# Causal attention with relative position bias, then a two-expert feed-forward with LayerNorm

A Trainium2 kernel in raw Bass, and a series of changes to it. Each change is traced through the code, then its result is given.

The kernel runs two blocks of hand-synchronised engine programs. The attention block loops over four batches. PE transposes and projects `x_in`, Pool and Vector split queries and keys into three bf16 parts, and Sync stacks them by DMA into two buffers of `q_st` and `k_st`. Per unit of four heads, PE writes scores into three PSUM slots, Vector adds `bias_t` near the diagonal, ACT takes the exponential and PE accumulates into `o_ps`, whose row sums later normalise `y_t`. The feed-forward block loops over eight 512-token tiles with projection, LayerNorm, a gate and three hidden networks, and counting semaphores order each producer and consumer.

## The inputs

The reference program's inputs, by name, type and shape:

~~~text
L0_attn_x: float32 [4, 1024, 256]
L0_attn_W_attn: float32 [768, 256]
L0_attn_b_attn: float32 [768]
L0_attn_W_proj: float32 [256, 256]
L0_attn_b_proj: float32 [256]
L0_attn_rel_emb: float32 [32, 16]
L0_ffn_gate_w: float32 [2, 256]
L0_ffn_w1: float32 [2, 256, 1024]
L0_ffn_b1: float32 [2, 1024]
L0_ffn_w2: float32 [2, 1024, 256]
L0_ffn_b2: float32 [2, 256]
L0_ffn_sw1: float32 [256, 1024]
L0_ffn_sb1: float32 [1024]
L0_ffn_sw2: float32 [1024, 256]
L0_ffn_sb2: float32 [256]
~~~

## The kernel

This version passes the check below.

~~~python
from contextlib import ExitStack
import numpy as np
import concourse.bass as bass
from concourse import mybir
F32 = mybir.dt.float32
F32R = mybir.dt.float32r
BF16 = mybir.dt.bfloat16
ALU = mybir.AluOpType
ACT = mybir.ActivationFunctionType
AX = mybir.AxisListType
P = 128
B, T, C = 4, 1024, 256
H, D = 16, 16
HID = 1024
E = 2
KC = C // P
TT = 512
NB = TT // P
TILES = B * T // TT
TPB = T // TT
HC = HID // P
UH = 4
UNITS = H // UH
KB = T // P
BUCKETS = 32
WIN = 2 * P
NPART = 3
STACK = 2 * NPART * D
GUARD = 3
KROWS = STACK + GUARD
EPS = 1e-5
MASKED = -1.0e30
STEPS = []
for half in range(TPB):
    whole, cut = [], []
    for j in range(KB):
        first = P * j - TT * half
        if first <= 0:
            whole.append((j, 0, TT))
        elif first < TT:
            cut.append((j, first, TT - first))
    STEPS += [(half, [(j, q, w, 0)]) for j, q, w in whole]
    a, b_, c = cut
    STEPS += [(half, [(a[0], a[1], a[2], 0), (c[0], c[1], c[2], a[2])]), (half, [(b_[0], b_[1], b_[2], 0)])]
NSTEP = len(STEPS)
HALF_END = [sum(s[0] <= half for s in STEPS) for half in range(TPB)]
PAIRS = UH // 2
SLOTS = 3
PBUFS = 4
def near(step):
    half, blocks = step
    out = []
    for j, q, w, col in blocks:
        first = TT * half + q - P * j
        if first < WIN:
            out.append((col, min(w, WIN - first), first))
    return out
NEAR_STEPS = [s for s in range(NSTEP) if near(STEPS[s])]
def bucket_rows():
    x = np.arange(3 * P) - P
    rp = np.maximum(x, 0)
    exact = BUCKETS // 2
    with np.errstate(divide="ignore"):
        large = exact + (np.log(rp.astype(np.float32) / np.float32(exact) + np.float32(1e-10))
                         / np.float32(np.log(128 / exact)) * np.float32(BUCKETS - exact)).astype(np.int32)
    bucket = np.where(rp < exact, rp, np.minimum(large, BUCKETS - 1))
    rows = np.zeros((BUCKETS, 3 * P), np.float32)
    rows[bucket, np.arange(3 * P)] += 1
    rows[BUCKETS - 1] -= 1
    return rows
def build(nc, x, w_attn, b_attn, w_proj, b_proj, rel_emb, gate_w, w1, b1, w2, b2, sw1, sb1, sw2, sb2,
          buckets, out):
    ctx = ExitStack()
    with ctx:
        def sem(name):
            return ctx.enter_context(nc.semaphore(name))
        def sb_in(stack, name, shape, dt=F32):
            return stack.enter_context(nc.sbuf_tensor(name, shape, dt))
        def sb(name, shape, dt=F32):
            return sb_in(ctx, name, shape, dt)
        bias_rows = nc.dram_tensor("bias_rows", [P, H, 3 * P], F32, kind="Internal").ap()
        rsum_rows = nc.dram_tensor("rsum_rows", [2, UH, T], F32, kind="Internal").ap()
        x_tiles = x.rearrange("b t c -> (b t) c").rearrange("(n k p) c -> p n k c", k=NB, p=P)
        out_tiles = out.rearrange("b t c -> (b t) c").rearrange("(n k p) c -> p n k c", k=NB, p=P)
        ident = sb("ident", [P, P])
        y_t = sb("y_t", [P, KC, B * T])
        wp_hi = sb("wp_hi", [P, KC, C], F32R)
        wp_lo = sb("wp_lo", [P, KC, C], F32R)
        bp_row = sb("bp_row", [P, C])
        slots = ctx.enter_context(nc.psum_tensor("slots", [P, SLOTS, 2, TT], F32))
        o_ps = ctx.enter_context(nc.psum_tensor("o_ps", [P, 2, TT], F32))
        attn = ExitStack()
        def at(name, shape, dt=F32):
            return sb_in(attn, name, shape, dt)
        wq_hi = at("wq_hi", [P, KC, 3 * C], F32R)
        wq_lo = at("wq_lo", [P, KC, 3 * C], F32R)
        qk_bias = at("qk_bias", [P, 2 * KC])
        bv_row = at("bv_row", [P, C])
        bias_t = at("bias_t", [P, H, WIN])
        x_in = at("x_in", [P, 2, NB, C])
        xt_hi = at("xt_hi", [P, KC, TT], F32R)
        xt_lo = at("xt_lo", [P, KC, TT], F32R)
        qk_f = at("qk_f", [P, 2, TT])
        qk_r = at("qk_r", [P, 2, TT])
        parts = at("parts", [P, 2 * KC, NPART, T], BF16)
        v_sb = at("v_sb", [P, KB, H, 2 * D])
        q_st = at("q_st", [P, 2, UH, T], BF16)
        k_st = at("k_st", [P, 2, UH, T], BF16)
        probs = at("probs", [P, PBUFS, 2, TT])
        o_sb = at("o_sb", [P, 2, TT])
        sums = at("sums", [UH * KB, P])
        rsums = at("rsums", [UH * KB, P])
        rs_row = at("rs_row", [P, T])
        stage_w = at("stage_w", [P, 6 + 2, C])
        attn_top = attn
        ld_w = sem("ld_w"); ld_small = sem("ld_small"); ld_bkt = sem("ld_bkt")
        pool_set = sem("pool_set"); bias_row_ps = sem("bias_row_ps"); bias_row_sb = sem("bias_row_sb")
        bias_row_out = sem("bias_row_out"); bias_t_in = sem("bias_t_in"); bias_t_ok = sem("bias_t_ok")
        wt_ps = sem("wt_ps"); wt_hi = sem("wt_hi"); wt_lo = sem("wt_lo"); qkb_ok = sem("qkb_ok")
        x_ld = [sem("x_ld0"), sem("x_ld1")]
        xt_ps = sem("xt_ps"); xt_h = sem("xt_h"); xt_l = sem("xt_l")
        qk_ps = sem("qk_ps"); qk_ev = sem("qk_ev"); v_ps = sem("v_ps"); v_ev = sem("v_ev")
        part1 = sem("part1"); rem1 = sem("rem1"); part2 = sem("part2"); part3 = sem("part3")
        st_ld = [sem("st_ld0"), sem("st_ld1")]
        s_ps = sem("s_ps"); biased = sem("biased"); exped = sem("exped"); pv_read = sem("pv_read")
        o_ev = sem("o_ev")
        o_out = [sem("o_out0"), sem("o_out1")]
        sum_in = sem("sum_in"); rsum_ok = sem("rsum_ok"); rs_in = sem("rs_in"); rs_dram = sem("rs_dram"); y_norm = sem("y_norm")
        SU = NSTEP * PAIRS
        SB = SU * UNITS
        ST_DMAS = 12 * UH
        NS = len(NEAR_STEPS) * PAIRS
        A_SLOTS = 4
        def w_of(kc, lo, hi, part):
            return (wq_hi if part == 0 else wq_lo)[:, kc, lo:hi]
        PRODUCTS = [(0, 0), (0, 1), (1, 0)]
        block = attn.enter_context(nc.Block())
        def load_stacks(sp, b, g):
            buf = g % 2
            if g >= 2:
                sp.wait_ge(s_ps, SB * b + SU * (g - 1))
            else:
                sp.wait_ge(s_ps, SB * b)
            for j in range(UH):
                row = (g % 2) * UH * D + j * D
                q_src = parts[row:row + D, g // 2]
                k_src = parts[row:row + D, KC + g // 2]
                for st, src, order in ((q_st, q_src, (0, 0, 0, 1, 1, 2)), (k_st, k_src, (0, 1, 2, 0, 1, 0))):
                    for r, part in enumerate(order):
                        sp.dma_start(st[D * r:D * r + D, buf, j], src[:, part]).then_inc(st_ld[buf], 16)
        def store_y(sp, b, g, half):
            u = UNITS * b + g
            sp.wait_ge(o_ev, 2 * u + half + 1)
            if half == 0:
                sp.wait_ge(rsum_ok, u)
            base = (g % 2) * UH * D
            for j in range(UH):
                sp.dma_start(y_t[base + D * j:base + D * j + D, g // 2, bass.ds(b * T + half * TT, TT)],
                             o_sb[32 * j:32 * j + D, half, :]).then_inc(o_out[half], 16)
                sp.dma_start(sums[KB * j + NB * half:KB * j + NB * half + NB, :],
                             o_sb[32 * j + D:32 * j + D + 1, half, :].rearrange("o (k q) -> o k q", q=P)
                             ).then_inc(sum_in, 16)
        def spread_sums(sp, b, g):
            u = UNITS * b + g
            sp.wait_ge(rsum_ok, u + 1)
            if g % 2 == 0:
                sp.wait_ge(y_norm, 2 * b + g // 2)
            sp.dma_start(rsum_rows[g % 2].rearrange("j (k q) -> (j k) q", q=P), rsums[:, :]).then_inc(rs_dram, 16)
            sp.wait_ge(rs_dram, 16 * (u + 1))
            base = (g % 2) * UH * D
            for j in range(UH):
                sp.dma_start(rs_row[base + D * j:base + D * j + D, :], rsum_rows[g % 2, j].partition_broadcast(D)
                             ).then_inc(rs_in, 16)
        @block.sync
        def _(sp):
            sp.dma_start(stage_w[:, 0:6, :], w_attn.rearrange("(n p) c -> p n c", p=P)).then_inc(ld_w, 16)
            sp.dma_start(stage_w[:, 6:8, :], w_proj.rearrange("(n p) c -> p n c", p=P)).then_inc(ld_w, 16)
            for t in range(2):
                sp.dma_start(x_in[:, t], x_tiles[:, t]).then_inc(x_ld[t], 16)
            sp.dma_start(rs_row[0:BUCKETS, 0:3 * P], buckets).then_inc(ld_bkt, 16)
            sp.dma_start(rs_row[0:BUCKETS, 512:512 + H], rel_emb).then_inc(ld_bkt, 16)
            sp.dma_start(qk_bias[:, :], b_attn[0:2 * C].rearrange("(n p) -> p n", p=P),
                         allow_slow_non_contiguous=True).then_inc(ld_small, 16)
            sp.dma_start(bv_row[:, :], b_attn[2 * C:3 * C].partition_broadcast(P)).then_inc(ld_small, 16)
            sp.dma_start(bp_row[:, :], b_proj.partition_broadcast(P)).then_inc(ld_small, 16)
            sp.wait_ge(bias_row_sb, 1)
            sp.dma_start(bias_rows.rearrange("p h x -> h p x"),
                         o_sb[0:H, 0, 0:3 * P].unsqueeze(1).to_broadcast([H, P, 3 * P])).then_inc(bias_row_out, 16)
            sp.wait_ge(bias_row_out, 16)
            skew = bass.AP(bias_rows.tensor, P, [[3 * P * H - 1, P], [3 * P, H], [1, WIN]])
            sp.dma_start(bias_t[:, :, :], skew).then_inc(bias_t_in, 16)
            with sp.Fori(0, B) as b:
                for g in range(UNITS):
                    if g == 0:
                        sp.wait_ge(part3, 4 * TPB * (b + 1))
                    load_stacks(sp, b, g)
                    if g == 0:
                        for t in range(TPB):
                            nxt = x.rearrange("b t c -> (b t) c")
                            row = ((b + 1) % B) * T + t * TT
                            sp.dma_start(x_in[:, t], nxt[bass.ds(row, TT)].rearrange("(k p) c -> p k c", p=P)
                                         ).then_inc(x_ld[t], 16)
                    if g >= 1:
                        for half in range(TPB):
                            store_y(sp, b, g - 1, half)
                        spread_sums(sp, b, g - 1)
                for half in range(TPB):
                    store_y(sp, b, UNITS - 1, half)
                spread_sums(sp, b, UNITS - 1)
        @block.gpsimd
        def _(pool):
            pool.memset(ident[:, :], 0.0).then_inc(pool_set, 1)
            pool.memset(v_sb[:, :, :, D:2 * D], 1.0).then_inc(pool_set, 1)
            pool.wait_ge(pool_set, 2)
            pool.memset(q_st[STACK:KROWS], 0.0).then_inc(pool_set, 1)
            pool.wait_ge(pool_set, 3)
            pool.memset(k_st[STACK:KROWS], 1.0).then_inc(pool_set, 1)
            pool.wait_ge(pool_set, 4)
            pool.affine_select(out=ident[:, :], in_=ident[:, :], compare_op=ALU.not_equal, fill=1.0, base=0,
                               pattern=[[-1, P]], channel_multiplier=1).then_inc(pool_set, 1)
            pool.wait_ge(bias_t_in, 16)
            pool.affine_select(out=bias_t[:, :, :], in_=bias_t[:, :, :], compare_op=ALU.is_ge, fill=MASKED,
                               base=0, pattern=[[0, H], [1, WIN]], channel_multiplier=-1).then_inc(bias_t_ok, 1)
            with pool.Fori(0, B) as b:
                for t in range(TPB):
                    for c in range(2 * KC):
                        n = 4 * TPB * b + 4 * t + c
                        pool.wait_ge(qk_ev, n + 1)
                        if c == 0 and t == 0:
                            pool.wait_ge(st_ld[1], 16 * ST_DMAS * 2 * b)
                        p1 = parts[:, c, 0, TT * t:TT * t + TT]
                        p2 = parts[:, c, 1, TT * t:TT * t + TT]
                        pool.wait_ge(pool_set, 5)
                        pool.tensor_copy(p1, qk_f[:, c % 2]).then_inc(part1, 1)
                        pool.wait_ge(rem1, n + 1)
                        pool.wait_ge(pool_set, 5)
                        pool.tensor_copy(p2, qk_r[:, c % 2]).then_inc(part2, 1)
                for m in range(KC):
                    pool.wait_ge(rs_in, 16 * UH * (UNITS * b + 2 * m + 2))
                    for half in range(2):
                        pool.wait_ge(o_out[half], 16 * UH * (UNITS * b + 2 * m + 2))
                    y = y_t[:, m, bass.ds(b * T, T)]
                    pool.tensor_tensor(y, y, rs_row[:, :], ALU.mult).then_inc(y_norm, 1)
        @block.scalar
        def _(act):
            for n in range(8):
                act.wait_ge(wt_ps, n + 1)
                dst = wq_hi[:, :, P * n:P * n + P] if n < 6 else wp_hi[:, :, P * (n - 6):P * (n - 6) + P]
                nc.scalar.activation(dst, slots[:, n % SLOTS, 0, 0:2 * P].rearrange("p (k o) -> p k o", k=KC),
                                     ACT.Copy).then_inc(wt_hi, 1)
            act.wait_ge(qkb_ok, 1)
            with act.Fori(0, B) as b:
                for t in range(TPB):
                    n = TPB * b + t
                    act.wait_ge(xt_ps, n + 1)
                    act.wait_ge(v_ps, n)
                    nc.scalar.activation(xt_hi[:, :, :], slots[:, (A_SLOTS * t) % SLOTS], ACT.Copy).then_inc(xt_h, 1)
                    for c in range(2 * KC):
                        m = 4 * n + c
                        act.wait_ge(qk_ps, 2 * n + c // 2 + 1)
                        act.wait_ge(part1, m - 1) if (t or c > 1) else act.wait_ge(part1, 4 * TPB * b)
                        act.wait_ge(rem1, m - 1) if (t or c > 1) else act.wait_ge(rem1, 4 * TPB * b)
                        nc.scalar.activation(qk_f[:, c % 2], slots[:, (A_SLOTS * t + 1 + c // 2) % SLOTS, c % 2],
                                             ACT.Identity, bias=qk_bias[:, c:c + 1],
                                             scale=float(D) ** -0.5 if c < KC else 1.0).then_inc(qk_ev, 1)
                for g in range(UNITS):
                    near_seen = 0
                    for s in range(NSTEP):
                        w = sum(x_[2] for x_ in STEPS[s][1])
                        for pair in range(PAIRS):
                            k = SU * g + PAIRS * s + pair
                            n = SB * b + k
                            if s in NEAR_STEPS:
                                act.wait_ge(biased, NS * (UNITS * b + g) + PAIRS * NEAR_STEPS.index(s) + pair + 1)
                            else:
                                act.wait_ge(s_ps, n + 1)
                            if k >= PBUFS:
                                act.wait_ge(pv_read, n - PBUFS + 1)
                            else:
                                act.wait_ge(pv_read, SB * b)
                            nc.scalar.activation(probs[:, k % PBUFS, :, 0:w], slots[:, k % SLOTS, :, 0:w],
                                                 ACT.Exp).then_inc(exped, 1)
        @block.vector
        def _(dve):
            dve.wait_ge(ld_small, 48)
            dve.tensor_scalar(qk_bias[:, 0:KC], qk_bias[:, 0:KC], float(D) ** -0.5, None, ALU.mult).then_inc(qkb_ok, 1)
            dve.wait_ge(bias_row_ps, 1)
            dve.tensor_copy(o_sb[0:H, 0, 0:3 * P], o_ps[0:H, 0, 0:3 * P]).then_inc(bias_row_sb, 1)
            for n in range(8):
                dve.wait_ge(wt_hi, n + 1)
                hi = wq_hi[:, :, P * n:P * n + P] if n < 6 else wp_hi[:, :, P * (n - 6):P * (n - 6) + P]
                lo = wq_lo[:, :, P * n:P * n + P] if n < 6 else wp_lo[:, :, P * (n - 6):P * (n - 6) + P]
                dve.tensor_tensor(lo, slots[:, n % SLOTS, 0, 0:2 * P].rearrange("p (k o) -> p k o", k=KC),
                                  hi.bitcast(F32), ALU.subtract).then_inc(wt_lo, 1)
            dve.wait_ge(bias_row_out, 16)
            dve.wait_ge(pool_set, 5)
            dve.wait_ge(bias_t_ok, 1)
            def evacuate(b, g, half):
                u = UNITS * b + g
                dve.wait_ge(pv_read, SB * b + SU * g + PAIRS * HALF_END[half])
                dve.wait_ge(o_out[half], 16 * UH * u)
                dve.wait_ge(sum_in, 16 * UH * 2 * u)
                dve.tensor_copy(o_sb[:, half], o_ps[:, half]).then_inc(o_ev, 1)
            def invert(b, g):
                u = UNITS * b + g
                dve.wait_ge(sum_in, 16 * UH * 2 * (u + 1))
                dve.wait_ge(rs_in, 16 * UH * u)
                dve.reciprocal(rsums[:, :], sums[:, :]).then_inc(rsum_ok, 1)
            with dve.Fori(0, B) as b:
                for t in range(TPB):
                    n = TPB * b + t
                    dve.wait_ge(xt_h, n + 1)
                    dve.tensor_tensor(xt_lo[:, :, :], slots[:, (A_SLOTS * t) % SLOTS], xt_hi[:, :, :].bitcast(F32),
                                      ALU.subtract).then_inc(xt_l, 1)
                    for c in range(2 * KC):
                        m = 4 * n + c
                        dve.wait_ge(part1, m + 1)
                        dve.wait_ge(part3, m)
                        dve.tensor_tensor(qk_r[:, c % 2], qk_f[:, c % 2], parts[:, c, 0, TT * t:TT * t + TT],
                                          ALU.subtract).then_inc(rem1, 1)
                        dve.wait_ge(part2, m + 1)
                        dve.tensor_tensor(parts[:, c, 2, TT * t:TT * t + TT], qk_r[:, c % 2],
                                          parts[:, c, 1, TT * t:TT * t + TT], ALU.subtract).then_inc(part3, 1)
                    dve.wait_ge(v_ps, n + 1)
                    v_slot = slots[:, (A_SLOTS * t + 3) % SLOTS]
                    dve.tensor_tensor(v_sb[:, NB * t:NB * t + NB, :, 0:D].rearrange("p k h d -> p k h d"),
                                      v_slot.rearrange("p a (k h d) -> p (a k) h d", k=2, d=D),
                                      bv_row[:, :].rearrange("p (h d) -> p h d", d=D).unsqueeze(1).to_broadcast([P, NB, H, D]),
                                      ALU.add).then_inc(v_ev, 1)
                for g in range(UNITS):
                    for s in range(NSTEP):
                        half, blocks = STEPS[s]
                        for pair in range(PAIRS):
                            k = SU * g + PAIRS * s + pair
                            if s not in NEAR_STEPS:
                                continue
                            dve.wait_ge(s_ps, SB * b + k + 1)
                            h0 = UH * g + 2 * pair
                            spans = near(STEPS[s])
                            for i, (col, w, first) in enumerate(spans):
                                tile = slots[:, k % SLOTS, :, col:col + w]
                                ins = dve.tensor_tensor(tile, tile, bias_t[:, h0:h0 + 2, first:first + w], ALU.add)
                            ins.then_inc(biased, 1)
                        if s == 1 and g >= 1:
                            evacuate(b, g - 1, 1)
                        if s == 4 and g >= 1:
                            invert(b, g - 1)
                        if s == 5:
                            evacuate(b, g, 0)
                evacuate(b, UNITS - 1, 1)
                invert(b, UNITS - 1)
        @block.tensor
        def _(pe):
            pe.wait_ge(ld_bkt, 32)
            pe.matmul(o_ps[0:H, 0, 0:3 * P], rs_row[0:BUCKETS, 512:512 + H], rs_row[0:BUCKETS, 0:3 * P],
                      start=True, stop=True).then_inc(bias_row_ps, 1)
            pe.wait_ge(ld_w, 32)
            pe.wait_ge(pool_set, 5)
            for n in range(8):
                if n >= SLOTS:
                    pe.wait_ge(wt_lo, n - SLOTS + 1)
                for kc in range(KC):
                    ins = pe.transpose(slots[:, n % SLOTS, 0, P * kc:P * kc + P], stage_w[:, n, P * kc:P * kc + P], ident[:, :])
                ins.then_inc(wt_ps, 1)
            pe.wait_ge(wt_lo, 8)
            def scores(b, g, s):
                half, blocks = STEPS[s]
                buf = g % 2
                for pair in range(PAIRS):
                    k = SU * g + PAIRS * s + pair
                    if k == 0:
                        pe.wait_ge(v_ev, TPB * (b + 1))
                        pe.wait_ge(qk_ev, 4 * TPB * (b + 1))
                    if k >= SLOTS:
                        pe.wait_ge(exped, SB * b + k - SLOTS + 1)
                    if s == 0 and pair == 0:
                        pe.wait_ge(st_ld[buf], 16 * ST_DMAS * (2 * b + g // 2 + 1))
                    for h in range(2):
                        j2 = 2 * pair + h
                        for j, q, w, col in blocks:
                            q0 = TT * half + q
                            ins = pe.matmul(slots[:, k % SLOTS, h, col:col + w], k_st[0:KROWS, buf, j2, P * j:P * j + P],
                                            q_st[0:KROWS, buf, j2, q0:q0 + w], start=True, stop=True)
                    ins.then_inc(s_ps, 1)
            def outputs(b, g, s):
                half, blocks = STEPS[s]
                k = SU * g + PAIRS * s
                pe.wait_ge(exped, SB * b + k + PAIRS)
                first = s == 0 or STEPS[s - 1][0] != half
                last = s == NSTEP - 1 or STEPS[s + 1][0] != half
                if first:
                    pe.wait_ge(o_ev, 2 * (UNITS * b + g) + half - 1) if (half or g) else pe.wait_ge(o_ev, 2 * UNITS * b)
                for i, (j, q, w, col) in enumerate(blocks):
                    for j2 in range(UH):
                        ins = pe.matmul(o_ps[32 * j2:32 * j2 + 2 * D, half, q:q + w], v_sb[:, j, UH * g + j2, :],
                                        probs[:, (k + j2 // 2) % PBUFS, j2 % 2, col:col + w],
                                        start=first and i == 0, stop=last and i == len(blocks) - 1)
                        if i == len(blocks) - 1 and j2 % 2:
                            ins.then_inc(pv_read, 1)
            with pe.Fori(0, B) as b:
                for t in range(TPB):
                    n = TPB * b + t
                    at_ = A_SLOTS * t
                    pe.wait_ge(x_ld[t], 16 * (b + 1))
                    if t == 0:
                        pe.wait_ge(exped, SB * b)
                    else:
                        pe.wait_ge(qk_ev, 4 * (n - 1) + 2)
                    for kc in range(KC):
                        for k in range(NB):
                            ins = pe.transpose(slots[:, at_ % SLOTS, kc, P * k:P * k + P],
                                               x_in[:, t, k, P * kc:P * kc + P], ident[:, :])
                    ins.then_inc(xt_ps, 1)
                    pe.wait_ge(xt_l, n + 1)
                    for c in range(2 * KC):
                        if c % 2 == 0 and t:
                            pe.wait_ge(qk_ev, 4 * n) if c == 0 else pe.wait_ge(v_ev, n)
                        for i, (a, w) in enumerate(PRODUCTS):
                            for kc in range(KC):
                                ins = pe.matmul(slots[:, (at_ + 1 + c // 2) % SLOTS, c % 2], w_of(kc, P * c, P * c + P, w),
                                                (xt_hi if a == 0 else xt_lo)[:, kc, :],
                                                start=(i == 0 and kc == 0), stop=(i == 2 and kc == KC - 1))
                        if c % 2:
                            ins.then_inc(qk_ps, 1)
                    pe.wait_ge(xt_l, n + 1)
                    for k in range(NB):
                        for i, (a, w) in enumerate(PRODUCTS):
                            for kc in range(KC):
                                ins = pe.matmul(slots[:, (at_ + 3) % SLOTS, k // 2, C * (k % 2):C * (k % 2) + C],
                                                (xt_hi if a == 0 else xt_lo)[:, kc, P * k:P * k + P],
                                                w_of(kc, 2 * C, 3 * C, w),
                                                start=(i == 0 and kc == 0), stop=(i == 2 and kc == KC - 1))
                    ins.then_inc(v_ps, 1)
                for g in range(UNITS):
                    for s in range(NSTEP + 1):
                        if s < NSTEP:
                            scores(b, g, s)
                        if s >= 1:
                            outputs(b, g, s - 1)
        attn.close()
        feed_forward(nc, ctx, slots, o_ps, ident, y_t, wp_hi, wp_lo, bp_row, x_tiles, out_tiles,
                     gate_w, (sw1, w1), (sb1, b1), (sw2, w2), (sb2, b2))
def feed_forward(nc, ctx, slots, o_ps, ident, y_t, wp_hi, wp_lo, bp_row, x_tiles, out_tiles,
                 gate_w, w1s, b1s, w2s, b2s):
    def sb(name, shape, dt=F32):
        return ctx.enter_context(nc.sbuf_tensor(name, shape, dt))
    def sem(name):
        return ctx.enter_context(nc.semaphore(name))
    M = 1 + E
    NQ = M * HC
    w1_d = [w1s[0]] + [w1s[1][e] for e in range(E)]
    w2_d = [w2s[0]] + [w2s[1][e] for e in range(E)]
    b1_d = [b1s[0]] + [b1s[1][e] for e in range(E)]
    b2_d = [b2s[0]] + [b2s[1][e] for e in range(E)]
    w1_hi = sb("w1_hi", [P, M, KC, HID], F32R); w1_lo = sb("w1_lo", [P, M, KC, HID], F32R)
    w2_hi = sb("w2_hi", [P, M, HC, C], F32R); w2_lo = sb("w2_lo", [P, M, HC, C], F32R)
    stage = sb("stage", [P, 2, HID])
    b1_c = sb("b1_c", [P, M, HC])
    rb_hi = sb("rb_hi", [P, E, HC], F32R); rb_lo = sb("rb_lo", [P, E, HC], F32R)
    rb_f = sb("rb_f", [P, E, HC])
    b2_r = sb("b2_r", [P, M, C])
    base0 = sb("base0", [P, C])
    dbase = sb("dbase", [P, C])
    gate_r = sb("gate_r", [P, E, C])
    junk = sb("junk", [P, C]); x1k = sb("x1k", [P, NB, C]); eps_c = sb("eps_c", [P, 1])
    x_sb = sb("x_sb", [P, NB, C])
    yh = sb("yh", [P, KC, TT], F32R); yl = sb("yl", [P, KC, TT], F32R)
    x1 = sb("x1", [P, NB, C])
    xt_hi = sb("x1t_hi", [P, KC, TT], F32R); xt_lo = sb("x1t_lo", [P, KC, TT], F32R)
    base = sb("base", [P, NB, C]); y2 = sb("y2", [P, NB, C]); o_out = sb("o_out", [P, NB, C])
    h_f = sb("h_f", [P, 2, TT]); h_hi = sb("h_hi", [P, 3, TT], F32R); h_lo = sb("h_lo", [P, 3, TT], F32R)
    stats = sb("stats", [P, NB, 6]); mv = sb("mv", [P, NB, 2]); sd = sb("sd", [P, NB]); rstd = sb("rstd", [P, NB])
    stats2 = sb("stats2", [P, NB, 6]); mv2 = sb("mv2", [P, NB, 2]); sd2 = sb("sd2", [P, NB]); rstd2 = sb("rstd2", [P, NB])
    score = sb("score", [P, E, NB]); of1 = sb("of1", [P, NB])
    mask = sb("mask", [P, E, NB])
    ld_stage = [sem("ld_stage0"), sem("ld_stage1")]
    ld_row = sem("ld_row"); w_hi_ok = sem("w_hi_ok"); w_lo_ok = sem("w_lo_ok"); rb_ok = sem("rb_ok"); rbh_ok = sem("rbh_ok")
    rbl_ok = sem("rbl_ok"); const_ps = sem("const_ps"); const_ok = sem("const_ok")
    x_ld2 = sem("x_ld2"); yh_ok = sem("yh_ok"); yl_ok = sem("yl_ok"); xb_ok = sem("xb_ok"); proj_ps = sem("proj_ps")
    r_ok = sem("r_ok"); st_ok = sem("st_ok"); mv_ok = sem("mv_ok"); sd_ok = sem("sd_ok"); rstd_ok = sem("rstd_ok")
    x1_ok = sem("x1_ok"); xt_ps2 = sem("xt_ps2"); xh_ok = sem("xh_ok"); xl_ok = sem("xl_ok")
    eps_ok = sem("eps_ok"); sum_ok = sem("sum_ok"); mask_ok = sem("mask_ok"); score_ok = sem("score_ok"); m_ok = sem("m_ok"); x1k_ok = sem("x1k_ok"); base_ok = sem("base_ok")
    l1_ps = sem("l1_ps"); hf_ok = sem("hf_ok"); hh_ok = sem("hh_ok"); hl_ok = sem("hl_ok"); l2_done = sem("l2_done")
    acc_ok = sem("acc_ok"); st2_ok = sem("st2_ok"); mv2_ok = sem("mv2_ok"); sd2_ok = sem("sd2_ok")
    rstd2_ok = sem("rstd2_ok"); o_ok = sem("o_ok"); stored = sem("stored")
    NW = M * 4
    PRODUCTS = [(0, 0), (0, 1), (1, 0)]
    l1_bank = [slots[:, 0, 0], slots[:, 0, 1]]
    acc_bank = [slots[:, 2, 0, 0:C], slots[:, 2, 1, 0:C], o_ps[:, 0, 0:C], o_ps[:, 1, 0:C]]
    two_banks = slots[:, 1]
    def piece(n, part):
        m, k = n // 4, n % 4
        if k < 2:
            return (w1_hi, w1_lo)[part][:, m, k, :]
        return (w2_hi, w2_lo)[part][:, m, NB * (k - 2):NB * (k - 2) + NB, :].rearrange("p k c -> p (k c)")
    LAST = TILES - 1
    LN1_AT, T_AT, LN2_AT, PROJ_AT = 11, NQ - 3, 4, 8
    def tiles(eng, body):
        body(0, False, True)
        with eng.Fori(1, LAST) as t:
            body(t, True, True)
        body(LAST, True, False)
    with nc.Block() as block:
        @block.sync
        def _(sp):
            for n in range(NW):
                m, k = n // 4, n % 4
                if n >= 2:
                    sp.wait_ge(w_lo_ok, n - 1)
                if k < 2:
                    sp.dma_start(stage[:, n % 2, :], w1_d[m][P * k:P * k + P, :]).then_inc(ld_stage[n % 2], 16)
                else:
                    src = w2_d[m][TT * (k - 2):TT * (k - 2) + TT, :].rearrange("(k p) c -> p k c", p=P)
                    sp.dma_start(stage[:, n % 2, :].rearrange("p (k c) -> p k c", c=C), src).then_inc(ld_stage[n % 2], 16)
                if n == 1:
                    for i in range(M):
                        sp.dma_start(b1_c[:, i, :], b1_d[i].rearrange("(k p) -> p k", p=P),
                                     allow_slow_non_contiguous=True).then_inc(ld_row, 16)
                        sp.dma_start(b2_r[:, i, :], b2_d[i].partition_broadcast(P)).then_inc(ld_row, 16)
                    for e in range(E):
                        sp.dma_start(gate_r[:, e, :], gate_w[e].partition_broadcast(P)).then_inc(ld_row, 16)
                    sp.dma_start(x_sb[:, :, :], x_tiles[:, 0]).then_inc(x_ld2, 16)
            def load_x(t):
                sp.wait_ge(r_ok, t)
                sp.dma_start(x_sb[:, :, :], at_tile(x_tiles, t)).then_inc(x_ld2, 16)
            def store(t):
                sp.wait_ge(o_ok, NB * (t + 1))
                sp.dma_start(at_tile(out_tiles, t), o_out[:, :, :]).then_inc(stored, 16)
            def body(t, before, after):
                if after:
                    load_x(t + 1)
                if before:
                    store(t - 1)
            tiles(sp, body)
            store(LAST)
            sp.wait_ge(stored, 16 * TILES)
        @block.gpsimd
        def _(pool):
            def prepare(t):
                pool.wait_ge(x_ld2, 16 * (t + 1))
                pool.tensor_tensor(x_sb[:, :, :], x_sb[:, :, :], bp_row[:, :].unsqueeze(1).to_broadcast([P, NB, C]),
                                   ALU.add).then_inc(xb_ok, 1)
                pool.wait_ge(yh_ok, t + 1)
                pool.tensor_tensor(yl[:, :, :], y_t[:, :, token(t)], yh[:, :, :].bitcast(F32), ALU.subtract).then_inc(yl_ok, 1)
                pool.wait_ge(x1_ok, NB * (t + 1))
                pool.wait_ge(base_ok, NB * t)
                pool.wait_ge(const_ok, 1)
                pool.tensor_tensor(x1k[:, :, :], x1[:, :, :], base0[:, :].unsqueeze(1).to_broadcast([P, NB, C]),
                                   ALU.add).then_inc(x1k_ok, 1)
            prepare(0)
            def body(t, before, after):
                if after:
                    prepare(t + 1)
            tiles(pool, body)
        @block.scalar
        def _(act):
            for n in range(NW):
                act.wait_ge(ld_stage[n % 2], 16 * (n // 2 + 1))
                nc.scalar.activation(piece(n, 0), stage[:, n % 2, :], ACT.Copy).then_inc(w_hi_ok, 1)
                if n == 1:
                    act.wait_ge(ld_row, 16 * (2 * M + E))
                    nc.scalar.activation(rb_f[:, :, :], b1_c[:, 1:M, :], ACT.Relu).then_inc(rb_ok, 1)
                    act.wait_ge(rb_ok, 1)
                    nc.scalar.activation(rb_hi[:, :, :], rb_f[:, :, :], ACT.Copy).then_inc(rbh_ok, 1)
            def high_y(t):
                act.wait_ge(proj_ps, t)
                nc.scalar.activation(yh[:, :, :], y_t[:, :, token(t)], ACT.Copy).then_inc(yh_ok, 1)
            def root1(t):
                act.wait_ge(mv_ok, NB * (t + 1))
                nc.scalar.activation(sd[:, :], mv[:, :, 1], ACT.Sqrt, bias=eps_c[:, 0:1]).then_inc(sd_ok, 1)
            def high_x1(t):
                act.wait_ge(xt_ps2, t + 1)
                act.wait_ge(l1_ps, NQ * t)
                nc.scalar.activation(xt_hi[:, :, :], two_banks, ACT.Copy).then_inc(xh_ok, 1)
            def root2(t):
                act.wait_ge(mv2_ok, NB * (t + 1))
                nc.scalar.activation(sd2[:, :], mv2[:, :, 1], ACT.Sqrt, bias=eps_c[:, 0:1]).then_inc(sd2_ok, 1)
            act.wait_ge(eps_ok, 1)
            high_y(0)
            root1(0)
            high_x1(0)
            def body(t, before, after):
                for q in range(NQ):
                    n = NQ * t + q
                    act.wait_ge(l1_ps, n + 1)
                    if q >= 2 or before:
                        act.wait_ge(hl_ok, n - 1)
                    nc.scalar.activation(h_f[:, q % 2], l1_bank[q % 2], ACT.Relu,
                                         bias=b1_c[:, q // HC, q % HC:q % HC + 1]).then_inc(hf_ok, 1)
                    act.wait_ge(hf_ok, n + 1)
                    if q >= 3 or before:
                        act.wait_ge(l2_done, n - 2)
                    nc.scalar.activation(h_hi[:, q % 3], h_f[:, q % 2], ACT.Copy).then_inc(hh_ok, 1)
                    if q == LN2_AT and before:
                        root2(t - 1)
                    if q == PROJ_AT - 4 and after:
                        high_y(t + 1)
                    if q == LN1_AT + 1 and after:
                        root1(t + 1)
                if after:
                    high_x1(t + 1)
            tiles(act, body)
            root2(LAST)
        @block.vector
        def _(dve):
            dve.memset(eps_c[:, :], EPS).then_inc(eps_ok, 1)
            for n in range(NW):
                dve.wait_ge(w_hi_ok, n + 1)
                dve.tensor_tensor(piece(n, 1), stage[:, n % 2, :], piece(n, 0).bitcast(F32), ALU.subtract).then_inc(w_lo_ok, 1)
                if n == 1:
                    dve.wait_ge(rbh_ok, 1)
                    dve.tensor_tensor(rb_lo[:, :, :], rb_f[:, :, :], rb_hi[:, :, :].bitcast(F32), ALU.subtract).then_inc(rbl_ok, 1)
            dve.tensor_tensor(base0[:, :], b2_r[:, 0], b2_r[:, 1], ALU.add).then_inc(sum_ok, 1)
            dve.wait_ge(sum_ok, 1)
            dve.tensor_tensor(base0[:, :], base0[:, :], b2_r[:, 2], ALU.add).then_inc(sum_ok, 1)
            dve.wait_ge(sum_ok, 2)
            dve.wait_ge(const_ps, 1)
            dve.tensor_copy(junk[:, :], slots[:, 0, 1, 0:C]).then_inc(sum_ok, 1)
            dve.wait_ge(sum_ok, 3)
            dve.tensor_tensor(dbase[:, :], slots[:, 0, 0, 0:C], junk[:, :], ALU.subtract).then_inc(sum_ok, 1)
            dve.wait_ge(sum_ok, 4)
            dve.tensor_tensor(base0[:, :], base0[:, :], junk[:, :], ALU.add).then_inc(const_ok, 1)
            def norm1(t):
                dve.wait_ge(proj_ps, t + 1)
                dve.wait_ge(xb_ok, t + 1)
                if not (isinstance(t, int) and t == 0):
                    dve.wait_ge(x1k_ok, t)
                    dve.wait_ge(xt_ps2, t)
                dve.tensor_tensor(x1[:, :, :], two_banks.rearrange("p a (k c) -> p (a k) c", c=C), x_sb[:, :, :],
                                  ALU.add).then_inc(r_ok, 1)
                dve.wait_ge(r_ok, t + 1)
                for k in range(NB):
                    dve.bn_stats(stats[:, k], x1[:, k]).then_inc(st_ok, 1)
                for k in range(NB):
                    dve.wait_ge(st_ok, NB * t + k + 1)
                    dve.wait_ge(eps_ok, 1)
                    dve.bn_aggr(mv[:, k], stats[:, k]).then_inc(mv_ok, 1)
            def norm1_end(t):
                dve.wait_ge(sd_ok, t + 1)
                dve.reciprocal(rstd[:, :], sd[:, :]).then_inc(rstd_ok, 1)
                dve.wait_ge(rstd_ok, t + 1)
                for k in range(NB):
                    dve.tensor_scalar(x1[:, k], x1[:, k], mv[:, k, 0:1], rstd[:, k:k + 1], ALU.subtract, ALU.mult
                                      ).then_inc(x1_ok, 1)
            def gate(t):
                dve.wait_ge(x1_ok, NB * (t + 1))
                for e in range(E):
                    for k in range(NB):
                        n = E * NB * t + NB * e + k
                        dve.wait_ge(score_ok, n)
                        dve.tensor_tensor_reduce(junk[:, :], x1[:, k], gate_r[:, e], 1.0, 0.0, ALU.mult, ALU.add,
                                                 score[:, e, k:k + 1]).then_inc(score_ok, 1)
                dve.wait_ge(score_ok, E * NB * (t + 1))
                dve.tensor_tensor(of1[:, :], score[:, 1], score[:, 0], ALU.is_gt).then_inc(m_ok, 1)
                dve.wait_ge(m_ok, t + 1)
                dve.wait_ge(x1k_ok, t + 1)
                for k in range(NB):
                    dve.scalar_tensor_tensor(base[:, k], dbase[:, :], of1[:, k:k + 1], x1k[:, k], ALU.mult, ALU.add
                                             ).then_inc(base_ok, 1)
            def take_mask(t):
                dve.wait_ge(m_ok, t + 1)
                dve.wait_ge(acc_ok, NB * M * t)
                dve.tensor_copy(mask[:, 1], of1[:, :]).then_inc(mask_ok, 1)
                dve.tensor_scalar(mask[:, 0], of1[:, :], -1.0, 1.0, ALU.mult, ALU.add).then_inc(mask_ok, 1)
                dve.wait_ge(mask_ok, E * (t + 1))
            def low_x1(t):
                dve.wait_ge(xh_ok, t + 1)
                dve.tensor_tensor(xt_lo[:, :, :], two_banks, xt_hi[:, :, :].bitcast(F32), ALU.subtract).then_inc(xl_ok, 1)
            def gather(t, m):
                for k in range(NB):
                    n = NB * M * t + NB * m + k
                    dve.wait_ge(l2_done, NQ * t + HC * (m + 1))
                    if m == 0:
                        dve.wait_ge(base_ok, NB * (t + 1))
                        dve.tensor_tensor(y2[:, k], acc_bank[k], base[:, k], ALU.add).then_inc(acc_ok, 1)
                    else:
                        dve.wait_ge(acc_ok, n - NB + 1)
                        dve.scalar_tensor_tensor(y2[:, k], acc_bank[k], mask[:, m - 1, k:k + 1], y2[:, k], ALU.mult, ALU.add
                                                 ).then_inc(acc_ok, 1)
            def norm2(t):
                dve.wait_ge(acc_ok, NB * M * (t + 1))
                for k in range(NB):
                    dve.bn_stats(stats2[:, k], y2[:, k]).then_inc(st2_ok, 1)
                for k in range(NB):
                    dve.wait_ge(st2_ok, NB * t + k + 1)
                    dve.wait_ge(eps_ok, 1)
                    dve.bn_aggr(mv2[:, k], stats2[:, k]).then_inc(mv2_ok, 1)
            def norm2_end(t):
                dve.wait_ge(sd2_ok, t + 1)
                dve.reciprocal(rstd2[:, :], sd2[:, :]).then_inc(rstd2_ok, 1)
                dve.wait_ge(rstd2_ok, t + 1)
                dve.wait_ge(stored, 16 * t)
                for k in range(NB):
                    dve.tensor_scalar(o_out[:, k], y2[:, k], mv2[:, k, 0:1], rstd2[:, k:k + 1], ALU.subtract, ALU.mult
                                      ).then_inc(o_ok, 1)
            norm1(0)
            norm1_end(0)
            gate(0)
            low_x1(0)
            def body(t, before, after):
                if before:
                    gather(t - 1, M - 1)
                take_mask(t)
                for q in range(NQ):
                    n = NQ * t + q
                    dve.wait_ge(hh_ok, n + 1)
                    dve.tensor_tensor(h_lo[:, q % 3], h_f[:, q % 2], h_hi[:, q % 3].bitcast(F32), ALU.subtract).then_inc(hl_ok, 1)
                    if before and q == LN2_AT - 2:
                        norm2(t - 1)
                    if before and q == LN2_AT + 1:
                        norm2_end(t - 1)
                    if q in (HC + 1, 2 * HC + 1):
                        gather(t, q // HC - 1)
                    if after and q == LN1_AT:
                        norm1(t + 1)
                    if after and q == LN1_AT + 2:
                        norm1_end(t + 1)
                    if after and q == LN1_AT + 3:
                        gate(t + 1)
                if after:
                    low_x1(t + 1)
            tiles(dve, body)
            gather(LAST, M - 1)
            norm2(LAST)
            norm2_end(LAST)
        @block.tensor
        def _(pe):
            pe.wait_ge(rbl_ok, 1)
            pe.wait_ge(w_lo_ok, NW)
            for e in range(E):
                for k in range(HC):
                    for i, (a, w) in enumerate(PRODUCTS):
                        ins = pe.matmul(slots[:, 0, e, 0:C],
                                        (rb_hi, rb_lo)[a][:, e, k:k + 1].to_broadcast([P, P]),
                                        (w2_hi, w2_lo)[w][:, 1 + e, k, :],
                                        start=(k == 0 and i == 0), stop=(k == HC - 1 and i == 2))
            ins.then_inc(const_ps, 1)
            def project(t):
                pe.wait_ge(yl_ok, t + 1)
                if not (isinstance(t, int) and t == 0):
                    pe.wait_ge(xl_ok, t)
                for k in range(NB):
                    for i, (a, w) in enumerate(PRODUCTS):
                        for kc in range(KC):
                            ins = pe.matmul(slots[:, 1, k // 2, C * (k % 2):C * (k % 2) + C],
                                            (yh, yl)[a][:, kc, P * k:P * k + P], (wp_hi, wp_lo)[w][:, kc, :],
                                            start=(i == 0 and kc == 0), stop=(i == 2 and kc == KC - 1))
                ins.then_inc(proj_ps, 1)
            def turn(t):
                pe.wait_ge(x1_ok, NB * (t + 1))
                for kc in range(KC):
                    for k in range(NB):
                        ins = pe.transpose(slots[:, 1, kc, P * k:P * k + P], x1[:, k, P * kc:P * kc + P], ident[:, :])
                ins.then_inc(xt_ps2, 1)
            def hidden(t, q, before):
                m, hc = q // HC, q % HC
                n = NQ * t + q
                if q == 0:
                    pe.wait_ge(xl_ok, t + 1)
                if q >= 2 or before:
                    pe.wait_ge(hf_ok, n - 1)
                for i, (a, w) in enumerate(PRODUCTS):
                    for kc in range(KC):
                        ins = pe.matmul(l1_bank[q % 2], (w1_hi, w1_lo)[w][:, m, kc, P * hc:P * hc + P],
                                        (xt_hi, xt_lo)[a][:, kc, :],
                                        start=(i == 0 and kc == 0), stop=(i == 2 and kc == KC - 1))
                ins.then_inc(l1_ps, 1)
            def output(t, q, before):
                m, hc = q // HC, q % HC
                n = NQ * t + q
                pe.wait_ge(hl_ok, n + 1)
                for k in range(NB):
                    if hc == 0 and (m or before):
                        pe.wait_ge(acc_ok, NB * M * t + NB * (m - 1) + k + 1)
                    for i, (a, w) in enumerate(PRODUCTS):
                        ins = pe.matmul(acc_bank[k], (h_hi, h_lo)[a][:, q % 3, P * k:P * k + P],
                                        (w2_hi, w2_lo)[w][:, m, hc, :],
                                        start=(hc == 0 and i == 0), stop=(hc == HC - 1 and i == 2))
                ins.then_inc(l2_done, 1)
            project(0)
            turn(0)
            def body(t, before, after):
                hidden(t, 0, before)
                hidden(t, 1, before)
                for q in range(NQ):
                    if q + 2 < NQ:
                        hidden(t, q + 2, before)
                    if after and q == PROJ_AT:
                        project(t + 1)
                    if after and q == NQ - 2:
                        turn(t + 1)
                    output(t, q, before)
            tiles(pe, body)
def token(t):
    return bass.ds(t * TT, TT)
def at_tile(dram, t):
    return dram[:, bass.ds(t, 1)].rearrange("p n k c -> p (n k) c")
_INS = ['L0_attn_x', 'L0_attn_W_attn', 'L0_attn_b_attn', 'L0_attn_W_proj', 'L0_attn_b_proj', 'L0_attn_rel_emb',
        'L0_ffn_gate_w', 'L0_ffn_w1', 'L0_ffn_b1', 'L0_ffn_w2', 'L0_ffn_b2', 'L0_ffn_sw1', 'L0_ffn_sb1',
        'L0_ffn_sw2', 'L0_ffn_sb2']
def kernel(**inputs):
    from concourse import bacc
    from concourse.bass_utils import run_bass_kernel_spmd
    nc = bacc.Bacc("TRN2", target_bir_lowering=False, num_devices=1)
    arrays, args = {}, []
    for name in _INS:
        arrays[name] = np.ascontiguousarray(inputs[name])
        args.append(nc.dram_tensor(name, arrays[name].shape, F32, kind="ExternalInput").ap())
    arrays["buckets"] = bucket_rows()
    args.append(nc.dram_tensor("buckets", arrays["buckets"].shape, F32, kind="ExternalInput").ap())
    args.append(nc.dram_tensor("out", (B, T, C), F32, kind="ExternalOutput").ap())
    build(nc, *args)
    return run_bass_kernel_spmd(nc, [arrays], core_ids=[0]).results[0]["out"]
~~~

## The check

Each version is built for the chip and then run in the instruction-level simulator with its race detector on. The run must end, and the outputs must be finite and agree with the reference within bounds. A version can fail by a data race (a PSUM bank conflict among them), a semaphore race, a deadlock, NaN or inf, wrong values, a read of memory that it has not written, or a refusal by the build. The simulator fills memory that was never written with NaN and refuses most reads of bytes that still belong to an earlier tile.

## Change 1, to the kernel above

~~~diff
--- before.py
+++ after.py
@@ -123,7 +123,7 @@
         part1 = sem("part1"); rem1 = sem("rem1"); part2 = sem("part2"); part3 = sem("part3")
         st_ld = [sem("st_ld0"), sem("st_ld1")]
         s_ps = sem("s_ps"); biased = sem("biased"); exped = sem("exped"); pv_read = sem("pv_read")
-        o_ev = sem("o_ev")
+        o_ev = sem("o_ev"); passed = sem("passed")
         o_out = [sem("o_out0"), sem("o_out1")]
         sum_in = sem("sum_in"); rsum_ok = sem("rsum_ok"); rs_in = sem("rs_in"); rs_dram = sem("rs_dram"); y_norm = sem("y_norm")
         SU = NSTEP * PAIRS
@@ -479,7 +479,7 @@
     x_ld2 = sem("x_ld2"); yh_ok = sem("yh_ok"); yl_ok = sem("yl_ok"); xb_ok = sem("xb_ok"); proj_ps = sem("proj_ps")
     r_ok = sem("r_ok"); st_ok = sem("st_ok"); mv_ok = sem("mv_ok"); sd_ok = sem("sd_ok"); rstd_ok = sem("rstd_ok")
     x1_ok = sem("x1_ok"); xt_ps2 = sem("xt_ps2"); xh_ok = sem("xh_ok"); xl_ok = sem("xl_ok")
-    eps_ok = sem("eps_ok"); sum_ok = sem("sum_ok"); mask_ok = sem("mask_ok"); score_ok = sem("score_ok"); m_ok = sem("m_ok"); x1k_ok = sem("x1k_ok"); base_ok = sem("base_ok")
+    eps_ok = sem("eps_ok"); passed = sem("passed_2"); sum_ok = sem("sum_ok"); mask_ok = sem("mask_ok"); score_ok = sem("score_ok"); m_ok = sem("m_ok"); x1k_ok = sem("x1k_ok"); base_ok = sem("base_ok")
     l1_ps = sem("l1_ps"); hf_ok = sem("hf_ok"); hh_ok = sem("hh_ok"); hl_ok = sem("hl_ok"); l2_done = sem("l2_done")
     acc_ok = sem("acc_ok"); st2_ok = sem("st2_ok"); mv2_ok = sem("mv2_ok"); sd2_ok = sem("sd2_ok")
     rstd2_ok = sem("rstd2_ok"); o_ok = sem("o_ok"); stored = sem("stored")
@@ -631,9 +631,9 @@
                 dve.wait_ge(r_ok, t + 1)
                 for k in range(NB):
                     dve.bn_stats(stats[:, k], x1[:, k]).then_inc(st_ok, 1)
-                for k in range(NB):
-                    dve.wait_ge(st_ok, NB * t + k + 1)
-                    dve.wait_ge(eps_ok, 1)
+                dve.wait_ge(st_ok, NB * (t + 1))
+                dve.sem_inc(passed, 1)
+                for k in range(NB):
                     dve.bn_aggr(mv[:, k], stats[:, k]).then_inc(mv_ok, 1)
             def norm1_end(t):
                 dve.wait_ge(sd_ok, t + 1)
@@ -681,9 +681,9 @@
                 dve.wait_ge(acc_ok, NB * M * (t + 1))
                 for k in range(NB):
                     dve.bn_stats(stats2[:, k], y2[:, k]).then_inc(st2_ok, 1)
-                for k in range(NB):
-                    dve.wait_ge(st2_ok, NB * t + k + 1)
-                    dve.wait_ge(eps_ok, 1)
+                dve.wait_ge(st2_ok, NB * (t + 1))
+                dve.sem_inc(passed, 1)
+                for k in range(NB):
                     dve.bn_aggr(mv2[:, k], stats2[:, k]).then_inc(mv2_ok, 1)
             def norm2_end(t):
                 dve.wait_ge(sd2_ok, t + 1)
~~~

The change replaces the waits before each `bn_aggr` in `norm1` and `norm2` with one wait for all `bn_stats` of the tile, followed by an increment of a new semaphore, `passed`. Two things are to be checked: whether every `bn_aggr` starts after the `bn_stats` result it reads has been written, and whether incrementing `passed`, on which no engine waits, leaves all other synchronisation intact.

Each `bn_stats` in `norm1` carries `.then_inc(st_ok, 1)`, four per tile, and `norm1` runs for tiles 0 to 7 in order. The count NB·(t + 1) = 4(t + 1) therefore exists only once all four of tile t are done. Such an update fires on instruction completion, as the Trainium skill's page "PSUM — Partial Sum Buffer" states. The wait stands before the loop of `bn_aggr`, so each finds its `stats[:, k]` written. In `norm2`, `st2_ok` counts four per tile for `stats2` with the same bound. The dropped `eps_ok` wait was for the memset of `eps_c`, while `bn_aggr` reads only statistics; ACT reads `eps_c` behind its own `act.wait_ge(eps_ok, 1)`.

`dve.sem_inc(passed, 1)` raises `passed_2` twice per tile, 16 in all, after the wait has passed. `bn_aggr` still raises `mv_ok` and `mv2_ok` by four per tile, the counts that `root1` and `root2` wait for. The 40 semaphores of `build` and 43 of `feed_forward` become 85, below the 256 that the page "Trainium Architecture — The Big Picture" gives a NeuronCore, of which some are reserved.

Verdict: it passes the check.

Result: the version passed the check.

## Change 2, on top of change 1

~~~diff
--- before.py
+++ after.py
@@ -139,8 +139,6 @@
             buf = g % 2
             if g >= 2:
                 sp.wait_ge(s_ps, SB * b + SU * (g - 1))
-            else:
-                sp.wait_ge(s_ps, SB * b)
             for j in range(UH):
                 row = (g % 2) * UH * D + j * D
                 q_src = parts[row:row + D, g // 2]
@@ -148,14 +146,14 @@
                 for st, src, order in ((q_st, q_src, (0, 0, 0, 1, 1, 2)), (k_st, k_src, (0, 1, 2, 0, 1, 0))):
                     for r, part in enumerate(order):
                         sp.dma_start(st[D * r:D * r + D, buf, j], src[:, part]).then_inc(st_ld[buf], 16)
-        def store_y(sp, b, g, half):
+        def store_y(sp, b, g, half, col):
             u = UNITS * b + g
             sp.wait_ge(o_ev, 2 * u + half + 1)
             if half == 0:
                 sp.wait_ge(rsum_ok, u)
             base = (g % 2) * UH * D
             for j in range(UH):
-                sp.dma_start(y_t[base + D * j:base + D * j + D, g // 2, bass.ds(b * T + half * TT, TT)],
+                sp.dma_start(y_t[base + D * j:base + D * j + D, g // 2, bass.ds(col, TT)],
                              o_sb[32 * j:32 * j + D, half, :]).then_inc(o_out[half], 16)
                 sp.dma_start(sums[KB * j + NB * half:KB * j + NB * half + NB, :],
                              o_sb[32 * j + D:32 * j + D + 1, half, :].rearrange("o (k q) -> o k q", q=P)
@@ -190,6 +188,8 @@
             skew = bass.AP(bias_rows.tensor, P, [[3 * P * H - 1, P], [3 * P, H], [1, WIN]])
             sp.dma_start(bias_t[:, :, :], skew).then_inc(bias_t_in, 16)
             with sp.Fori(0, B) as b:
+                nxt_batch = sp.snap(((b + 1) % B) * T)
+                y_cols = [sp.snap(b * T + half * TT) for half in range(TPB)]
                 for g in range(UNITS):
                     if g == 0:
                         sp.wait_ge(part3, 4 * TPB * (b + 1))
@@ -197,15 +197,14 @@
                     if g == 0:
                         for t in range(TPB):
                             nxt = x.rearrange("b t c -> (b t) c")
-                            row = ((b + 1) % B) * T + t * TT
-                            sp.dma_start(x_in[:, t], nxt[bass.ds(row, TT)].rearrange("(k p) c -> p k c", p=P)
+                            sp.dma_start(x_in[:, t], nxt[bass.ds(nxt_batch + t * TT, TT)].rearrange("(k p) c -> p k c", p=P)
                                          ).then_inc(x_ld[t], 16)
                     if g >= 1:
                         for half in range(TPB):
-                            store_y(sp, b, g - 1, half)
+                            store_y(sp, b, g - 1, half, y_cols[half])
                         spread_sums(sp, b, g - 1)
                 for half in range(TPB):
-                    store_y(sp, b, UNITS - 1, half)
+                    store_y(sp, b, UNITS - 1, half, y_cols[half])
                 spread_sums(sp, b, UNITS - 1)
         @block.gpsimd
         def _(pool):
~~~

The change removes the `s_ps` wait for the first two units in `load_stacks` and snaps the offsets of the `x_in` loads and `y_t` stores once per batch. Two things are to be checked: whether the `part3` wait orders each rewrite of `q_st` and `k_st` after the preceding batch's reads, and whether `nxt_batch` and `y_cols` hold the right offsets at every use.

The preceding batch reads buffer 0 last in unit 2 and buffer 1 last in unit 3, pairs 40 to 79 of its 80 score pairs. The eight `part3` increments of batch b follow `xt_h`, which follows `xt_ps`, raised by PE transposes placed after those matmuls. The Trainium skill's page "TensorE: Matmul & The Clock Gate" states that MATMULs, transposes among them, complete in program order, so all 80 pairs are finished. Sync passes `sp.wait_ge(part3, 4 * TPB * (b + 1))` before the load of unit 0, and the load of unit 1 stands behind it. Units 2 and 3 keep `s_ps` waits at 80b + 20 and 80b + 40, the ends of units 0 and 1.

All three snaps are taken anew in each iteration of `b`. `nxt_batch` is 1024, 2048, 3072, 0; with `t * TT` the last slice ends at row 4096 of 4096. `y_cols[half]` is b·1024 + half·512. Units 0 to 2 are stored at `g` = 1 to 3 and unit 3 after that loop, all within iteration b, so the column fits all four.

Verdict: it passes the check.

Result: the version passed the check.

## Change 3, to the kernel above

~~~diff
--- before.py
+++ after.py
@@ -78,7 +78,7 @@
             return stack.enter_context(nc.sbuf_tensor(name, shape, dt))
         def sb(name, shape, dt=F32):
             return sb_in(ctx, name, shape, dt)
-        bias_rows = nc.dram_tensor("bias_rows", [P, H, 3 * P], F32, kind="Internal").ap()
+        bias_rows = nc.dram_tensor("bias_rows", [H, 3 * P], F32, kind="Internal").ap()
         rsum_rows = nc.dram_tensor("rsum_rows", [2, UH, T], F32, kind="Internal").ap()
         x_tiles = x.rearrange("b t c -> (b t) c").rearrange("(n k p) c -> p n k c", k=NB, p=P)
         out_tiles = out.rearrange("b t c -> (b t) c").rearrange("(n k p) c -> p n k c", k=NB, p=P)
@@ -184,10 +184,9 @@
             sp.dma_start(bv_row[:, :], b_attn[2 * C:3 * C].partition_broadcast(P)).then_inc(ld_small, 16)
             sp.dma_start(bp_row[:, :], b_proj.partition_broadcast(P)).then_inc(ld_small, 16)
             sp.wait_ge(bias_row_sb, 1)
-            sp.dma_start(bias_rows.rearrange("p h x -> h p x"),
-                         o_sb[0:H, 0, 0:3 * P].unsqueeze(1).to_broadcast([H, P, 3 * P])).then_inc(bias_row_out, 16)
+            sp.dma_start(bias_rows, o_sb[0:H, 0, 0:3 * P]).then_inc(bias_row_out, 16)
             sp.wait_ge(bias_row_out, 16)
-            skew = bass.AP(bias_rows.tensor, P, [[3 * P * H - 1, P], [3 * P, H], [1, WIN]])
+            skew = bass.AP(bias_rows.tensor, P, [[-1, P], [3 * P, H], [1, WIN]])
             sp.dma_start(bias_t[:, :, :], skew).then_inc(bias_t_in, 16)
             with sp.Fori(0, B) as b:
                 for g in range(UNITS):
@@ -211,11 +210,10 @@
         def _(pool):
             pool.memset(ident[:, :], 0.0).then_inc(pool_set, 1)
             pool.memset(v_sb[:, :, :, D:2 * D], 1.0).then_inc(pool_set, 1)
-            pool.wait_ge(pool_set, 2)
-            pool.memset(q_st[STACK:KROWS], 0.0).then_inc(pool_set, 1)
-            pool.wait_ge(pool_set, 3)
-            pool.memset(k_st[STACK:KROWS], 1.0).then_inc(pool_set, 1)
-            pool.wait_ge(pool_set, 4)
+            for buf in range(2):
+                pool.memset(q_st[STACK:KROWS, buf], 0.0).then_inc(pool_set, 1)
+                pool.memset(k_st[STACK:KROWS, buf], 1.0).then_inc(pool_set, 1)
+            pool.wait_ge(pool_set, 6)
             pool.affine_select(out=ident[:, :], in_=ident[:, :], compare_op=ALU.not_equal, fill=1.0, base=0,
                                pattern=[[-1, P]], channel_multiplier=1).then_inc(pool_set, 1)
             pool.wait_ge(bias_t_in, 16)
@@ -230,10 +228,8 @@
                             pool.wait_ge(st_ld[1], 16 * ST_DMAS * 2 * b)
                         p1 = parts[:, c, 0, TT * t:TT * t + TT]
                         p2 = parts[:, c, 1, TT * t:TT * t + TT]
-                        pool.wait_ge(pool_set, 5)
                         pool.tensor_copy(p1, qk_f[:, c % 2]).then_inc(part1, 1)
                         pool.wait_ge(rem1, n + 1)
-                        pool.wait_ge(pool_set, 5)
                         pool.tensor_copy(p2, qk_r[:, c % 2]).then_inc(part2, 1)
                 for m in range(KC):
                     pool.wait_ge(rs_in, 16 * UH * (UNITS * b + 2 * m + 2))
@@ -293,7 +289,7 @@
                 dve.tensor_tensor(lo, slots[:, n % SLOTS, 0, 0:2 * P].rearrange("p (k o) -> p k o", k=KC),
                                   hi.bitcast(F32), ALU.subtract).then_inc(wt_lo, 1)
             dve.wait_ge(bias_row_out, 16)
-            dve.wait_ge(pool_set, 5)
+            dve.wait_ge(pool_set, 7)
             dve.wait_ge(bias_t_ok, 1)
             def evacuate(b, g, half):
                 u = UNITS * b + g
@@ -355,7 +351,7 @@
             pe.matmul(o_ps[0:H, 0, 0:3 * P], rs_row[0:BUCKETS, 512:512 + H], rs_row[0:BUCKETS, 0:3 * P],
                       start=True, stop=True).then_inc(bias_row_ps, 1)
             pe.wait_ge(ld_w, 32)
-            pe.wait_ge(pool_set, 5)
+            pe.wait_ge(pool_set, 7)
             for n in range(8):
                 if n >= SLOTS:
                     pe.wait_ge(wt_lo, n - SLOTS + 1)
@@ -633,7 +629,6 @@
                     dve.bn_stats(stats[:, k], x1[:, k]).then_inc(st_ok, 1)
                 for k in range(NB):
                     dve.wait_ge(st_ok, NB * t + k + 1)
-                    dve.wait_ge(eps_ok, 1)
                     dve.bn_aggr(mv[:, k], stats[:, k]).then_inc(mv_ok, 1)
             def norm1_end(t):
                 dve.wait_ge(sd_ok, t + 1)
@@ -659,7 +654,6 @@
                                              ).then_inc(base_ok, 1)
             def take_mask(t):
                 dve.wait_ge(m_ok, t + 1)
-                dve.wait_ge(acc_ok, NB * M * t)
                 dve.tensor_copy(mask[:, 1], of1[:, :]).then_inc(mask_ok, 1)
                 dve.tensor_scalar(mask[:, 0], of1[:, :], -1.0, 1.0, ALU.mult, ALU.add).then_inc(mask_ok, 1)
                 dve.wait_ge(mask_ok, E * (t + 1))
@@ -683,7 +677,6 @@
                     dve.bn_stats(stats2[:, k], y2[:, k]).then_inc(st2_ok, 1)
                 for k in range(NB):
                     dve.wait_ge(st2_ok, NB * t + k + 1)
-                    dve.wait_ge(eps_ok, 1)
                     dve.bn_aggr(mv2[:, k], stats2[:, k]).then_inc(mv2_ok, 1)
             def norm2_end(t):
                 dve.wait_ge(sd2_ok, t + 1)
~~~

The change stores `bias_rows` once instead of per partition, reading it with a step of -1, splits the `q_st` and `k_st` memsets by buffer, and drops several waits. Two things are to be checked: whether `skew` reads the intended elements inside `bias_rows` for every partition, and whether `take_mask` overwrites `mask` only after the preceding tile's last `gather` has read it.

`bias_rows` now holds 16 rows of 384 floats, and `skew` starts at element 128. For partition p, head h and column x it names element 128 − p + 384h + x. Partition 0 reads columns 128 to 383 of a row, partition 127 columns 1 to 256, and the largest element is 15·384 + 383 = 6143, the last of 6144. The elements are the intended ones and lie inside the tensor. Their direction is what fails: dim 0 of this DRAM source is `[-1, P]`, where the kernel's pattern stepped forward by `3 * P * H - 1` = 6143. The compiler takes a backward step through DRAM in a later dim only, so it refuses `sp.dma_start(bias_t[:, :, :], skew)`.

`gather(t - 1, M - 1)` reads `mask[:, 1]` in four instructions, and `take_mask(t)` rewrites it next, behind only `m_ok`, which `gate(t)` raised earlier, at q = 14. No wait orders that rewrite after the reads, a second risk. It would need a running program to show, and the build ends first.

Verdict: the build refuses it.

Result: the version was refused by the build.

~~~text
ValueError: I-64: neuron-cc cannot compile the DMA traced at kernel.py:190. Its source access pattern on bias_rows is [[-1, 128], [384, 16], [1, 256]] ([step, count] in elements, after Bass reshaped it to match the other side), starting at element 128. Dim 0 has a step of -1, and only a later dim may step backwards through DRAM. Issue one DMA for each step of dim 0, or copy in forward order and reorder afterwards (a matmul with a flipped identity reverses the partitions of finite values).
  line 806, in kernel: return run_bass_kernel_spmd(nc, [arrays], core_ids=[0]).results[0]["out"]
~~~
